# A change to a kernel

A Trainium2 kernel in raw Bass. Each change is traced through the code before it is run; then its result is given, and at the end why.

## The inputs

From the reference program:

~~~python
kernel_name = 'mk_vit_tower_cls_d4_tok_img768_r4_22caa5'
~~~

The reference program's inputs, by name, type and shape:

~~~text
x: float32 [64, 3, 84, 84]
cls_tok: float32 [1, 1, 192]
L0_tok_conv_w: float32 [192, 3, 16, 16]
L0_tok_conv_b: float32 [192]
L0_tok_pos_table: float32 [1024, 192]
L0_attn_qA: float32 [192, 48]
L0_attn_qB: float32 [48, 192]
L0_attn_kA: float32 [192, 48]
L0_attn_kB: float32 [48, 192]
L0_attn_vA: float32 [192, 48]
L0_attn_vB: float32 [48, 192]
L0_attn_o_w: float32 [192, 192]
L0_ffn_gate_w: float32 [192, 32]
L0_ffn_gate_b: float32 [32]
L0_ffn_w1: float32 [32, 192, 768]
L0_ffn_b1: float32 [32, 768]
L0_ffn_w2: float32 [32, 768, 192]
L0_ffn_b2: float32 [32, 192]
L1_attn_qkv_w: float32 [2304, 192]
L1_attn_proj_w: float32 [192, 768]
L1_attn_proj_b: float32 [192]
L1_attn_tab_kv: float32 [30, 64]
L1_attn_tab_kh: float32 [30, 64]
L1_attn_tab_vv: float32 [30, 64]
L1_attn_tab_vh: float32 [30, 64]
L1_ffn_Wg: float32 [192, 8]
L1_ffn_W1: float32 [8, 192, 768]
L1_ffn_b1: float32 [8, 768]
L1_ffn_W2: float32 [8, 768, 192]
L1_ffn_b2: float32 [8, 192]
L2_attn_qkv_w: float32 [576, 192]
L2_attn_proj_w: float32 [192, 192]
L2_attn_proj_b: float32 [192]
L2_attn_rand_matrix: float32 [12, 16, 32]
L2_ffn_ln1_g: float32 [192]
L2_ffn_ln1_b: float32 [192]
L2_ffn_in_w: float32 [576, 192]
L2_ffn_in_b: float32 [576]
L2_ffn_out_w: float32 [192, 192]
L2_ffn_out_b: float32 [192]
L2_ffn_mlp_w1: float32 [192, 768]
L2_ffn_mlp_b1: float32 [768]
L2_ffn_mlp_w2: float32 [768, 192]
L2_ffn_mlp_b2: float32 [192]
L2_ffn_ln2_g: float32 [192]
L2_ffn_ln2_b: float32 [192]
L2_ffn_gate_w: float32 [4, 192]
L2_ffn_gate_b: float32 [4]
L2_ffn_exp_w1: float32 [4, 192, 768]
L2_ffn_exp_b1: float32 [4, 768]
L2_ffn_exp_w2: float32 [4, 768, 192]
L2_ffn_exp_b2: float32 [4, 192]
L3_attn_Wq: float32 [192, 192]
L3_attn_bq: float32 [192]
L3_attn_Wk: float32 [192, 192]
L3_attn_bk: float32 [192]
L3_attn_Wv: float32 [192, 192]
L3_attn_bv: float32 [192]
L3_attn_Wo: float32 [192, 192]
L3_attn_bo: float32 [192]
L3_ffn_g1: float32 [192]
L3_ffn_b1: float32 [192]
L3_ffn_g2: float32 [192]
L3_ffn_b2: float32 [192]
L3_ffn_Wr: float32 [192]
L3_ffn_br: float32 []
L3_ffn_Wq: float32 [192, 192]
L3_ffn_bq: float32 [192]
L3_ffn_Wk: float32 [192, 192]
L3_ffn_bk: float32 [192]
L3_ffn_Wv: float32 [192, 192]
L3_ffn_bv: float32 [192]
L3_ffn_Wo: float32 [192, 192]
L3_ffn_bo: float32 [192]
L3_ffn_Wm: float32 [192, 192]
L3_ffn_bm: float32 [192]
L3_ffn_W1: float32 [192, 768]
L3_ffn_bf1: float32 [768]
L3_ffn_W2: float32 [768, 192]
L3_ffn_bf2: float32 [192]
~~~

## The kernel

This version passes the check below. Parts that the changes do not touch are left out, as marked.

~~~python
import numpy as np
import concourse.bass as bass
from concourse import mybir
from contextlib import ExitStack
F32 = mybir.dt.float32
F32R = mybir.dt.float32r
I32 = mybir.dt.int32
ALU = mybir.AluOpType
ACT = mybir.ActivationFunctionType
AX = mybir.AxisListType
D = 192
DA = 128
DB = D - DA
IMG, SLOT = 64, 26
# ... lines 15 to 28 left out
        self.sem, self.at = sem, at
class Attention:
    def __init__(self, dram, kind, H, d, G, qk, qcol, vcol, C, dve_steps, scale=1.0, bias=None, vb=None, ob=None,
                 no=2, R=96, NC=2, low_rank=False, mix=False):
        self.dram, self.kind, self.H, self.d, self.G = dram, kind, H, d, G
# ... lines 34 to 36 left out
        self.R, self.NC, self.HCH, self.low_rank, self.mix = R, NC, H // NC, low_rank, mix
class Columns:
    def __init__(self, spec):
        self.at, self.n = {}, 0
# ... lines 41 to 43 left out
    def __getitem__(self, name):
        a, w = self.at[name]
        return slice(a, a + w)
    def lo(self, name):
        return self.at[name][0]
SHAPE_COLS = Columns([("ident", 128), ("head16", 6), ("head32", 3), ("head64", 2), ("cos", SLOT), ("sin", SLOT),
# ... lines 50 to 61 left out
def vit_tower(nc, a, out, stop=99):
# ... lines 63 to 71 left out
    with ctx:
# ... lines 73 to 101 left out
        cv = ExitStack()
        pix = sb("pix", [128, PIX // 128, TOK], scope=cv)
        conv_w = sb("conv_w", [128, PIX // 128, D], scope=cv)
        tok0 = sb("tok0", [128, TILES, D], scope=cv)
        conv_row = sb("conv_row", [1, TOK + D], scope=cv)
        cv.close()
        AW, NARROW, MIXED_END = 5760, 2304, 3584
        nr = ExitStack()
        sb("wp_narrow", [128, NARROW], F32R, nr)
        spare = sb("spare", [128, AW - NARROW], scope=nr)
        sb("wp_narrow_low", [128, NARROW], F32R, nr)
        spare_low = sb("spare_low", [128, AW - NARROW], scope=nr)
        nr.close()
        at = ExitStack()
        wp_hi = sb("wp_hi", [128, AW], F32R, at)
        wp_lo = sb("wp_lo", [128, AW], F32R, at)
        xs = sb("xs", [128, 3, 2, 128], F32R, at)
        o_hi = sb("o_hi", [128, 6 * 208], F32R, at)
        o_lo = sb("o_lo", [128, 6 * 208], F32R, at)
        rw = ExitStack()
        wp_raw = sb("wp_raw", [128, AW], scope=rw)
        low = sb("low", [48, 3 * 256 + 5 * D], scope=rw)
        rw.close()
        q_t = sb("q_t", [128, 4 * 424], scope=at)
        k_t = sb("k_t", [128, 4, 416], scope=at)
        k_x = sb("k_x", [128, 12 * 416], scope=at)
        v_x = sb("v_x", [128, 2 * 1536 + 128], scope=at)
        z_t = [sb(f"z_t{j}", [128, 12, SLOT], scope=at) for j in range(2)]
        p_t = [sb(f"p_t{j}", [128, 12, 32], scope=at) for j in range(2)]
        p_x = [sb(f"p_x{j}", [128, 12, 32], scope=at) for j in range(2)]
        o_f = sb("o_f", [128, 6 * 208], scope=at)
        m12 = sb("m12", [128, 4, 12], scope=at)
        rel = [sb(f"rel{j}", [128, 12, 20], scope=at) for j in range(2)]
        rel_p = sb("rel_p", [128, 12, 5, 10], scope=at)
        rel_u = sb("rel_u", [128, 2, 12, 5], scope=at)
        rel_a = sb("rel_a", [128, 12, 32], scope=at)
        at.close()
        bank = [pb(f"bank{j}") for j in range(8)]
# ... lines 140 to 146 stand in the diff
        s["consts_in"].at = s["w_in0"].at = s["w_in1"].at = s["att_in"].at = s["out_done"].at = s["bridge"].at = 0
        s["phase_done"].at = s["conv_in"].at = 0
        phases = []
        def base(**adds):
            b = {k: signals[k].at for k in adds}
            for k, v in adds.items():
                signals[k].at += v
            return b
        def hold(eng):
            eng.sem_inc(s["holds"].sem, 1)
        def chain(eng, sig, n):
            def link(ins):
                ins.then_inc(sig.sem, 1)
                n[0] += 1
                eng.wait_ge(sig.sem, n[0])
            return link
        def beside(phase, *others):
            def in_turn(parts):
                def run_parts(eng):
                    for part in parts:
                        part(eng)
                return run_parts
            all_of = (phase,) + others
            return {kind: in_turn([ph[kind] for ph in all_of if kind in ph]) for kind in
                    ("sync", "tensor", "scalar", "vector", "gpsimd") if any(kind in ph for ph in all_of)}
        def preload(func):
            c = 156 + (ACT.Sqrt, ACT.Exp).index(func) if func in (ACT.Sqrt, ACT.Exp) else 158
            nc.scalar.activation(sml[:, c:c + 1], shp[:, 0:1], func)
        def bc(ap, shape):
            return ap.to_broadcast(shape)
        def conv_phase():
            b = base(job_full=TILES, job_used=TILES)
            def tensor(pe):
                pe.wait_ge(s["conv_in"].sem, 32)
                PC = PIX // 128
                def product(t, c):
                    nc.tensor.matmul(bank[t % 8][:, 0:D], pix[:, c, 128 * t:128 * t + 128], conv_w[:, c, :],
                                     start=c == 0, stop=False)
                def bias(t):
                    nc.tensor.matmul(bank[t % 8][:, 0:D], conv_row[0:1, 128 * t:128 * t + 128],
                                     conv_row[0:1, TOK:TOK + D], start=False, stop=True)\
                        .then_inc(s["job_full"].sem, 1)
# ... lines 189 to 194 left out
                for t in range(8, TILES):
                    pe.wait_ge(s["job_used"].sem, b["job_used"] + t - 7)
# ... lines 197 to 199 left out
            def vector(dve):
                dve.wait_ge(s["consts_in"].sem, 16 * CONSTS)
                for t in range(TILES):
                    dve.wait_ge(s["job_full"].sem, b["job_full"] + t + 1)
                    nc.vector.tensor_tensor(h_tok[:, t, :], bank[t % 8][:, 0:D], tok0[:, t, :],
                                            ALU.add).then_inc(s["job_used"].sem, 1)
            phases.append(dict(tensor=tensor, vector=vector))
        def norm_phase(src, dst, *others):
            b = base(dve_step=2 * TILES + 2, act_step=1, scale_full=1)
# ... lines 209 to 240 left out
        def features_phase(src, *others, ln=None, norm_of=None):
            b = base(t_full=4, t_used=4, dve_step=2 * TILES + 4, root=4, normed=4, hi_full=4, scale_full=4, lo_full=4, hi_step=8 if ln else 0)
# ... lines 243 to 255 left out
            def scalar(act):
# ... lines 257 to 268 left out
                def high(i):
                    t0, n = TBLK[i]
                    act.wait_ge(s["t_full"].sem, b["t_full"] + i + 1)
                    for part in range(2):
                        src_p = banks(i, n)[part]
                        c = slice(128 * t0, 128 * (t0 + n))
# ... lines 275 to 297 left out
            def vector(dve):
# ... lines 299 to 327 left out
                for i, (t0, n) in enumerate(TBLK):
                    dve.wait_ge(s["hi_full"].sem, b["hi_full"] + i + 1)
                    c = slice(128 * t0, 128 * (t0 + n))
# ... lines 331 to 349 left out
        def gates(E, g_col, gb_col, kind):
            steps = {"softmax": 8, "top1": 12, "top2": 24}[kind]
            b = base(dve_step=steps, job_full=6, job_used=4, t_full=TILES, t_used=TILES, act_step=1)
# ... lines 353 to 355 left out
            G = gate[:, :, 0:E]
            def logits(pe):
                pe.wait_ge(s["dve_step"].sem, b["dve_step"] + 2)
                NJ = TOK // 4
                for j in range(4):
                    c = slice(NJ * j, NJ * (j + 1))
                    five(bank[j][0:E, 0:NJ], [gw_hi[:, 0, 0:E], gw_hi[:, 1, 0:E]],
                         [gw_lo[:, 0, 0:E], gw_lo[:, 1, 0:E]], xa_hi[:, c], xa_lo[:, c], xb[:, c], True)\
                        .then_inc(s["job_full"].sem, 1)
                pe.wait_ge(s["job_used"].sem, b["job_used"] + 4)
# ... lines 366 to 373 left out
                ins.then_inc(s["job_full"].sem, 1)
            def turn(pe):
                pe.wait_ge(s["job_full"].sem, b["job_full"] + 6)
# ... lines 377 to 382 left out
            def exponents(act):
                NJ = TOK // 4
                for j in range(4):
                    act.wait_ge(s["job_full"].sem, b["job_full"] + j + 1)
                    nc.scalar.activation(gate_t[0:E, NJ * j:NJ * (j + 1)], bank[j][0:E, 0:NJ], ACT.Identity)\
                        .then_inc(s["job_used"].sem, 1)
# ... lines 389 to 398 left out
            def vector(dve):
# ... lines 400 to 404 left out
                dve.wait_ge(s["job_full"].sem, b["job_full"] + 5)
# ... lines 406 to 449 left out
                dve.sem_inc(s["job_full"].sem, 1)
            return dict(tensor=(logits, turn), scalar=(exponents, keep_turned), vector=vector)
        def expert_weights(E, dram, after):
            b = base(w_split=4 * E, w_in0=16 * ((E + 1) // 2), w_in1=16 * (E // 2))
# ... lines 454 to 476 left out
        def experts_phase(E, dram, b1_col, b2_col, res, func, weights, gating=None):
            b = base(h_full=24 * E, h_act=24 * E, h_split=24 * E, y_full=TILES * (E + 1),
# ... lines 479 to 510 left out
            def tensor(pe):
# ... lines 512 to 525 left out
                def up(e, j, k):
                    t0, nt = BLOCKS[k]
                    c = slice(128 * t0, 128 * (t0 + nt))
                    for m in range(HC):
# ... lines 530 to 532 left out
                        mc = slice(128 * m, 128 * m + 128)
# ... lines 534 to 536 left out
                def down(e, j, k):
                    t0, nt = BLOCKS[k]
                    for t in range(nt):
# ... lines 540 to 544 left out
                        c = slice(128 * t, 128 * t + 128)
# ... lines 546 to 628 left out
        def add_back_phase(res, *others):
            b = base(t_full=TILES, t_used=TILES)
            ident = shp[:, SHAPE_COLS["ident"]]
            def tensor(pe):
                for t in range(TILES):
                    if t >= 8:
                        pe.wait_ge(s["t_used"].sem, b["t_used"] + t - 7)
                    c = slice(128 * t, 128 * t + 128)
# ... lines 637 to 645 left out
        def quantise_phase(x):
            b = base(dve_step=10, t_full=1, job_full=1)
# ... lines 648 to 650 left out
            def tensor(pe):
# ... lines 652 to 655 left out
                nc.tensor.matmul(bank[1][:, 0:1], row[0:1, ROW_COLS["ones"]], one[0:1, :], start=True, stop=True)\
                    .then_inc(s["job_full"].sem, 1)
            def vector(dve):
# ... lines 659 to 664 left out
                dve.wait_ge(s["job_full"].sem, b["job_full"] + 1)
# ... lines 666 to 674 left out
        def route_phase():
            KEEP = max(1, int(round(0.15 * SLOT)))
            b = base(dve_step=9 + 4 * 2 + 4 * 4, job_full=4 + 12, job_used=4 + 12, bridge=112)
# ... lines 678 to 687 left out
            def sync(sp):
                sp.wait_ge(s["phase_done"].sem, 3 * ROUTE[0])
                sp.dma_start(k_x[0:IMG, 1800:1800 + SLOT * SLOT], a["earlier"]).then_inc(s["bridge"].sem, 16)
                sp.wait_ge(s["job_used"].sem, b["job_used"] + 4)
# ... lines 692 to 700 left out
            def tensor(pe):
                pe.wait_ge(s["dve_step"].sem, b["dve_step"] + 2)
                for j in range(4):
                    c = slice(NJ * j, NJ * (j + 1))
                    five(bank[j][0:2, 0:NJ], [gw_hi[:, 0, 0:2], gw_hi[:, 1, 0:2]],
                         [gw_lo[:, 0, 0:2], gw_lo[:, 1, 0:2]], xa_hi[:, c], xa_lo[:, c], xb[:, c], True)\
                        .then_inc(s["job_full"].sem, 1)
                pe.wait_ge(s["bridge"].sem, b["bridge"] + 112)
                for x in range(12):
                    r, j = BROADCAST[x]
                    pe.wait_ge(s["job_used"].sem, b["job_used"] + (4 if x < 4 else x + 1))
                    src = (w_row, s_row, m_row)[r]
                    nc.tensor.matmul(bank[4 + x % 4][:, 0:NJ], row[0:1, ROW_COLS["ones"]],
                                     src[:, NJ * j:NJ * (j + 1)], start=True, stop=True).then_inc(s["job_full"].sem, 1)
            def scalar(act):
                for j in range(4):
                    act.wait_ge(s["job_full"].sem, b["job_full"] + j + 1)
                    nc.scalar.activation(s_row[:, NJ * j:NJ * (j + 1)], bank[j][0:1, 0:NJ], ACT.Sigmoid,
                                         bias=row[0:1, ROW_COLS.lo("L3_br"):ROW_COLS.lo("L3_br") + 1])\
                        .then_inc(s["job_used"].sem, 1)
            def vector(dve):
# ... lines 722 to 744 left out
                for x in range(12):
                    r, j = BROADCAST[x]
                    dve.wait_ge(s["job_full"].sem, b["job_full"] + 4 + x + 1)
                    p = bank[4 + x % 4][:, 0:NJ]
                    c = slice(NJ * j, NJ * (j + 1))
                    mc = slice(NJ // SLOT * j, NJ // SLOT * (j + 1))
                    if r == 0:
                        nc.vector.tensor_tensor(o_f[:, 0:NJ], feat[:, 0, c], p, ALU.mult)
                        link(nc.vector.tensor_tensor(o_f[:, NJ:2 * NJ], feat[:, 1, c], p, ALU.mult))
                        nc.vector.tensor_reduce(pool[:, :, mc], o_f[:, 0:2 * NJ].rearrange(
                            "p (c m t) -> p c m t", c=2, t=SLOT), AX.X, ALU.add).then_inc(s["job_used"].sem, 1)
                        dve.wait_ge(s["job_used"].sem, b["job_used"] + 4 + x + 1)
                        link(nc.vector.memset(sml[:, 140:141], 0.0))
                    elif r == 1:
# ... lines 759 to 763 left out
                        t.then_inc(s["job_used"].sem, 1)
                        dve.wait_ge(s["job_used"].sem, b["job_used"] + 4 + x + 1)
                        link(nc.vector.tensor_tensor(feat[:, :, c], feat[:, :, c], o_f[:, 0:2 * NJ].rearrange(
                            "p (c n) -> p c n", c=2), ALU.add))
                    else:
                        nc.vector.tensor_copy(mask_b[:, c], p)
                        nc.vector.tensor_copy(mask_row[:, c], p[0:1, :])
                        nc.vector.tensor_scalar(o_f[:, 0:NJ], p, -1.0, 1.0, ALU.mult, ALU.add)\
                            .then_inc(s["job_used"].sem, 1)
                        dve.wait_ge(s["job_used"].sem, b["job_used"] + 4 + x + 1)
# ... lines 774 to 788 left out
        def attention_weights(cfg, after):
            cols = 2 * cfg.C + (cfg.no + (2 if cfg.mix else 0)) * D
            low_rank = cfg.low_rank
            b = base(att_in=32 if low_rank else 16, att_hi=1, att_ready=1, pool_step=1, lo_full=0, job_full=10 if low_rank else 0,
                     job_used=10 if low_rank else 0)
# ... lines 794 to 803 left out
            def tensor(pe):
# ... lines 805 to 808 left out
                for m in range(5):
                    f = (0, 0, 1, 1, 2)[m]
                    for k in range(2):
                        n = 2 * m + k
                        if n >= 4:
                            pe.wait_ge(s["job_used"].sem, b["job_used"] + n - 3)
                        nc.tensor.matmul(bank[n % 4][:, 0:D], low[:, 256 * f + 128 * k:256 * f + 128 * k + 128],
                                         low[:, 768 + D * m:768 + D * m + D], start=True, stop=True)\
                            .then_inc(s["job_full"].sem, 1)
            def scalar(act):
                for m in range(5 if low_rank else 0):
                    for k in range(2):
                        n = 2 * m + k
                        act.wait_ge(s["job_full"].sem, b["job_full"] + n + 1)
                        c = k * cfg.C + D * m
                        nc.scalar.activation(wp_raw[:, c:c + D], bank[n % 4][:, 0:D], ACT.Identity)\
                            .then_inc(s["job_used"].sem, 1)
                act.wait_ge(s["att_in"].sem, b["att_in"] + (32 if low_rank else 16))
                if low_rank:
                    act.wait_ge(s["job_used"].sem, b["job_used"] + 10)
# ... lines 829 to 839 left out
        def attention_phase(cfg):
            G, R, NC, HCH, H, d, no = cfg.G, cfg.R, cfg.NC, cfg.HCH, cfg.H, cfg.d, cfg.no
            NI, n = IMG // (4 * G), 4 * G * SLOT
            QW = n + 8
            W = H * d
            halves = 2 if W > 512 else 1
            HH, WH = H // halves, W // halves
# ... lines 847 to 867 left out
            PROJECTED = {"+qk": qk_order, "+k": qk_order[:half], "+q": qk_order[half:]}
            def jobs_of(steps):
                jobs = []
                for step in steps:
                    name, g = (step, 0) if isinstance(step, str) else step
                    if name in PROJECTED:
                        jobs += [("qk", y) for y in PROJECTED[name]]
                    elif name in ("+fq", "+fk"):
                        jobs += [(name[1:], c) for c in range(4)]
                    elif name in ("+v", "v"):
                        jobs += [(name, (g, v)) for v in range(halves)]
                    elif name == "+scores" and rel_kind:
                        jobs.append(("rel", g))
                    elif name == "mass":
                        jobs.append(("mass", g))
                    elif name == "out":
                        jobs += [("out", 0), ("out", 1)]
                return jobs
            def is_next(step):
                return (step if isinstance(step, str) else step[0])[0] == "+"
            first_steps = [step for step in order if is_next(step)]
            last_steps = [step for step in order if not is_next(step)]
            J, JA = len(jobs_of(order)), len(jobs_of(first_steps))
            class Body:
                def __init__(self, steps, i, j0):
                    self.steps, self.i, self.j0 = steps, i, j0
                    self.first, self.last = steps is first_steps, steps is last_steps
                    self.at = {job: j0 + y for y, job in enumerate(jobs_of(steps))}
                def nth(self, name):
                    return self.at[name]
            all_bodies = [Body(first_steps, -1, 0)] + [Body(order, i, JA + J * i) for i in range(NI - 1)]
            all_bodies.append(Body(last_steps, NI - 1, JA + J * (NI - 1)))
            def v_job(t):
                i, g = divmod(t, G)
                if ("v", (g, 0)) in all_bodies[i + 1].at:
                    return all_bodies[i + 1].nth(("v", (g, halves - 1)))
                return all_bodies[i].nth(("+v", (g, halves - 1)))
            def bodies(eng, run):
# ... lines 906 to 912 stand in the diff
            heads = shp[0:R, SHAPE_COLS[{16: "head16", 32: "head32", 64: "head64"}[cfg.R // HCH]]]
            def w_part(w, k, c0, m):
                return w[:, k * cfg.C + c0:k * cfg.C + c0 + m]
            def w_pair(w, c0, m):
                return [w_part(w, 0, c0, m), w_part(w, 1, c0, m)]
            def qcols(c):
                return slice(c * QW, c * QW + n)
            def wo(w, k, c0):
                return w[:, 2 * cfg.C + k * D + c0:2 * cfg.C + k * D + c0 + 128]
            def bank_of(x):
                return bank[6 + x % 2]
            q_turned = spare[0:R, 0:2 * n]
            k_feat = spare[0:R, 0:4 * n]
            squares = spare[0:R, 4 * n:8 * n]
            mixed = wp_hi[:, NARROW:NARROW + 3 * n].rearrange("p (c n) -> p c n", c=3)
            k_flat = k_feat if cfg.kind == "performer" else k_t[0:R, :, :].rearrange("p c n -> p (c n)")
            rel_table = k_x[:, 2560:2816]
            rel_mass = [k_x[:, 2816 + 384 * j:3200 + 384 * j] for j in range(2)]
            def k_chunk(c):
                return k_flat[:, n * c:n * c + n]
            p_bd = [n_tok[:, :, :].rearrange("p t d -> p (t d)")[:, 104 * H * j:104 * H * (j + 1)]
                    .rearrange("p (h n) -> p h n", n=104) for j in range(2)]
            def spots(j, at, copies, copy_step, heads, step):
                part = v_x[:, 1536 * j + at:1536 * j + at + 1]
                return bass.AP(part.tensor, part.offset, [part.ap[0], [copy_step, copies], [step, heads], [1, d]])
            def gpsimd(pool):
                nc.gpsimd.memset(n_tok[:, :, :], 0.0).then_inc(s["bd_zero"].sem, 1)
                if rel_kind:
                    nc.gpsimd.memset(rel_table, 0.0).then_inc(s["rel_table"].sem, 1)
                    pool.wait_ge(s["rel_table"].sem, b["rel_table"] + 1)
                    for k in range(4):
                        nc.gpsimd.tensor_copy(rel_table[32 * k:32 * k + 20, 64 * k:64 * k + 64],
# ... lines 945 to 956 stand in the diff
                def job(body, name):
                    pe.wait_ge(s["job_used"].sem, b["job_used"] + body.nth(name) - 1)
                    return bank_of(body.at[name])
                def scores(body, i, g):
                    t = G * i + g
                    pe.wait_ge(s_free.sem, s_free_at + t - 1)
                    if g == 0:
                        pe.wait_ge(s["k_done"].sem, b["k_done"] + i + 1)
                        last = ("fq", 3) if cfg.kind == "performer" else ("qk", qk_order[-1])
                        pe.wait_ge(s["job_used"].sem, b["job_used"] + body.nth(last) + 1)
                    o = bank[4 + g % 2]
                    for im in range(4):
                        m = SLOT * (4 * g + im)
                        for c in range(NC):
                            kx = k_x[0:R, c * HCH * n:(c + 1) * HCH * n].rearrange("p (h n) -> p h n", n=n)
                            w = HCH * SLOT
                            ins = nc.tensor.matmul(o[32 * im:32 * im + 32, c * w:(c + 1) * w],
                                                   q_t[0:R, c * QW + m:c * QW + m + 32], kx[:, :, m:m + SLOT],
                                                   start=True, stop=True)
                    ins.then_inc(s["s_full"].sem, 1)
                def rel_scores(body, g):
                    o = job(body, ("rel", g))
                    for im in range(4):
                        m = SLOT * (4 * g + im)
                        for c in range(NC):
                            ins = nc.tensor.matmul(o[32 * im:32 * im + 32, 40 * c:40 * c + 40],
                                                   q_t[0:R, c * QW + m:c * QW + m + 32],
                                                   dat[0:R, DATA_COLS["tabk"]], start=True, stop=True)
                    ins.then_inc(s["job_full"].sem, 1)
                def mass(body, g):
                    pe.wait_ge(s["px_full"].sem, b["px_full"] + G * body.i + g + 1)
                    o = job(body, ("mass", g))
                    for k in range(3):
                        ins = nc.tensor.transpose(o[:, 128 * k:128 * k + 128],
                                                  rel_a[:, 4 * k:4 * k + 4, :].rearrange("p h s -> p (h s)"),
                                                  shp[:, SHAPE_COLS["ident"]])
                    ins.then_inc(s["job_full"].sem, 1)
                def values(body, g):
# ... lines 995 to 1000 stand in the diff
                    for v in range(halves):
                        pe.wait_ge(s["av_used"].sem, b["av_used"] + halves * t + v - 3)
                        ob = bank[halves * g + v]
                        if no == 2:
                            for c, hs in enumerate((range(H * 2 // 3), range(H * 2 // 3, H))):
                                for h in hs:
                                    ins = product(ob[:, 104 * c:104 * c + 104], h, h == hs[0], h == hs[-1])
                        else:
                            if v == 0:
                                pe.wait_ge(s["rel_table"].sem, b["rel_table"] + 5)
                                pe.wait_ge(s["job_used"].sem, b["job_used"] + body.nth(("mass", g)) + 1)
                            for k in range(3):
                                c, p = divmod(3 * v + k, 2)
                                o = ob[:, 104 * k:104 * k + 104]
                                product(o, 2 * (3 * v + k), True, False)
                                product(o, 2 * (3 * v + k) + 1, False, False)
                                part = rel_mass[g][:, 128 * c:128 * c + 128].rearrange("p (b s) -> p b s", s=32)
                                ins = nc.tensor.matmul(o, rel_table[:, 128 * p:128 * p + 128], part[:, :, 0:SLOT],
                                                       start=False, stop=True)
                        ins.then_inc(s["av_full"].sem, 1)
                def projections(body, ys):
                    m = bass.ds(n * (body.i + 1), n)
                    for y in ys:
                        o = job(body, ("qk", y))
                        c0 = cfg.qcol(y)
                        hold(pe)
                        five(o[0:R, 0:n], w_pair(wp_hi, c0, R), w_pair(wp_lo, c0, R), xa_hi[:, m], xa_lo[:, m],
                             xb[:, m], True).then_inc(s["job_full"].sem, 1)
                def features(body, f):
                    first = 0 if f == "fq" else 2
                    pe.wait_ge(s["qk_ready"].sem, b["qk_ready"] + 2 * (body.i + 1) + (1 if f == "fk" else 2))
                    for c in range(4):
                        o = job(body, (f, c))[0:96, 0:n]
                        r0 = DATA_COLS.lo("rand") + D * (c // 2) + 96 * (c % 2)
                        h0 = SHAPE_COLS.lo("halfnorm") + 96 * (c % 2)
                        nc.tensor.matmul(o, dat[0:96, r0:r0 + 96], k_t[0:96, first + c // 2, 0:n],
                                         start=True, stop=False)
                        q0 = n * (first + c // 2)
                        nc.tensor.matmul(o, shp[0:96, h0:h0 + 96], squares[:, q0:q0 + n],
                                         start=False, stop=True).then_inc(s["job_full"].sem, 1)
                def value_projection(body, name, g):
                    t = G * (body.i + (name == "+v")) + g
                    pe.wait_ge(s["staged"].sem, b["staged"] + 3 * (t + 1))
                    for v in range(halves):
                        o = job(body, (name, (g, v)))[:, 0:WH]
                        c0 = cfg.vcol + WH * v
                        five(o, w_pair(wp_hi, c0, WH), w_pair(wp_lo, c0, WH), xs[:, 0, t % 2, :], xs[:, 1, t % 2, :],
                             xs[:, 2, t % 2, :], False).then_inc(s["job_full"].sem, 1)
                def project_out(body):
                    pe.wait_ge(s["o_split"].sem, b["o_split"] + body.i + 1)
                    for k in range(2):
# ... lines 1052 to 1062 left out
                        else:
                            for f in range(no):
                                fc = slice(n * f, n * f + n)
# ... lines 1066 to 1069 left out
                        ins.then_inc(s["job_full"].sem, 1)
# ... lines 1071 to 1092 left out
            def scalar(act):
                act.wait_ge(s["att_ready"].sem, ready)
                act.wait_ge(s["bd_zero"].sem, b["bd_zero"] + 1)
                def job(body, name):
                    act.wait_ge(s["job_full"].sem, b["job_full"] + body.nth(name) + 1)
                    return bank_of(body.at[name])
                def projections(body, ys):
                    if cfg.kind != "performer":
                        act.wait_ge(s["k_done"].sem, b["k_done"] + body.i + 1)
                    for y in ys:
                        kind, c = qk[y]
                        p = job(body, ("qk", y))[0:R, 0:n]
                        if cfg.kind == "performer":
                            ins = nc.scalar.activation(k_t[0:R, y, 0:n], p, ACT.Identity,
                                                       scale=float(cfg.d) ** -0.25)
                            ins.then_inc(s["job_used"].sem, 1)
# ... lines 1109 to 1113 left out
                            ins = nc.scalar.activation(dst, p, ACT.Identity, bias=dat[0:R, col:col + 1])
                        else:
                            ins = nc.scalar.activation(dst, p, ACT.Identity)
                        ins.then_inc(s["job_used"].sem, 1)
                    if cfg.kind == "performer":
                        act.wait_ge(s["job_used"].sem, b["job_used"] + body.nth(("qk", qk_order[-1])) + 1)
                        for y in (2, 3, 0, 1):
                            ins = nc.scalar.activation(squares[:, n * y:n * y + n], k_t[0:R, y, 0:n], ACT.Square)
                            if y in (3, 1):
                                ins.then_inc(s["qk_ready"].sem, 1)
                def features(body, f):
                    if f == "fk":
                        act.wait_ge(s["k_done"].sem, b["k_done"] + body.i + 1)
                    for c in range(4):
                        dst = q_t[0:96, qcols(c)] if f == "fq" else k_chunk(c)
                        nc.scalar.activation(dst, job(body, (f, c))[0:96, 0:n], ACT.Exp)\
                            .then_inc(s["job_used"].sem, 1)
                def value_projection(body, name, g):
                    t = G * (body.i + (name == "+v")) + g
                    j = g % 2
                    for v in range(halves):
                        p = job(body, (name, (g, v)))[:, 0:WH]
                        if v == 0 and t > 1:
                            act.wait_ge(s["av_full"].sem, b["av_full"] + halves * (t - 1))
                        if no == 2:
                            low_heads = H * 2 // 3
                            ph = p.rearrange("p (u h d) -> p u h d", u=1, d=d)
                            nc.scalar.activation(spots(j, 0, 1, 0, low_heads, 128 + d), ph[:, :, 0:low_heads, :],
                                                 ACT.Identity)
                            ins = nc.scalar.activation(spots(j, 128 * low_heads, 2, 64, H - low_heads, 128 + d),
                                                       ph[:, :, low_heads:H, :].to_broadcast([128, 2, H - low_heads, d]),
                                                       ACT.Identity)
                        else:
                            ph = p.rearrange("p (k u d) -> p u k d", u=2, d=d)
                            ins = nc.scalar.activation(spots(j, 768 * v, 2, 192, 3, 256), ph, ACT.Identity)
                        ins.then_inc(s["job_used"].sem, 1)
                def blocks(body, g):
                    t = G * body.i + g
# ... lines 1152 to 1158 stand in the diff
                    ins.then_inc(s["bd_full"].sem, 1)
                def mass(body, g):
                    nc.scalar.activation(rel_mass[g], job(body, ("mass", g))[:, 0:384], ACT.Identity)\
                        .then_inc(s["job_used"].sem, 1)
                def rel_scores(body, g):
                    nc.scalar.activation(rel[g][:, :, :].rearrange("p h r -> p (h r)"),
                                         job(body, ("rel", g))[:, 0:240], ACT.Identity)\
                        .then_inc(s["job_used"].sem, 1)
                def exponents(i, g):
                    t = G * i + g
                    act.wait_ge(s["z_full"].sem, b["z_full"] + t + 1)
                    act.wait_ge(s["px_full"].sem, b["px_full"] + t - 1)
                    nc.scalar.activation(p_t[g % 2][:, 0:H, 0:SLOT], z_t[g % 2][:, 0:H, :],
                                         ACT.Exp, scale=cfg.scale).then_inc(s["p_full"].sem, 1)
                def values(body, g):
                    t = G * body.i + g
                    if g == 0:
                        act.wait_ge(s["o_split"].sem, b["o_split"] + body.i)
                    m = no // halves
                    o4 = o_f[:, 0:no * n].rearrange("p (c g n) -> p c g n", c=no, g=G)
                    for v in range(halves):
                        act.wait_ge(s["av_full"].sem, b["av_full"] + halves * t + v + 1)
                        src = bank[halves * g + v][:, 0:104 * m].rearrange("p (c n) -> p c n", c=m)
                        dst = o4[:, v * m:v * m + m, g, :]
                        if cfg.vb:
                            for c in range(no):
                                col = DATA_COLS.lo(cfg.vb) + c
                                ins = nc.scalar.activation(dst[:, c], src[:, c], ACT.Identity,
                                                           bias=dat[:, col:col + 1])
                        else:
                            ins = nc.scalar.activation(dst, src, ACT.Identity)
                        ins.then_inc(s["av_used"].sem, 1)
                def project_out(body):
                    for k in range(2):
                        o = job(body, ("out", k))[:, 0:n]
                        hold(act)
                        dst = feat[:, k, bass.ds(n * body.i, n)]
                        if cfg.ob:
# ... lines 1197 to 1200 left out
                        ins.then_inc(s["job_used"].sem, 1)
                def steps(body):
                    exps = cfg.kind in ("softmax", "rel", "causal")
                    for step in body.steps:
# ... lines 1205 to 1211 left out
                        elif name == "bd":
                            blocks(body, g)
# ... lines 1214 to 1226 left out
            def vector(dve):
# ... lines 1228 to 1232 left out
                def spread(body):
                    if cfg.kind == "causal":
                        dve.wait_ge(s["job_used"].sem, b["job_used"] + body.nth(("qk", qk_order[-1])) + 1)
# ... lines 1236 to 1244 left out
                    for c in range(NC):
                        last = ("fk", c) if cfg.kind == "performer" else ("qk", qk.index(("k", c)))
                        dve.wait_ge(s["job_used"].sem, b["job_used"] + body.nth(last) + 1)
# ... lines 1248 to 1251 left out
                    ins.then_inc(s["k_done"].sem, 1)
                n3 = [128, H, SLOT]
                def shift(body, i, g):
                    t = G * i + g
                    j = g % 2
                    sc = bank[4 + j][:, 0:H * SLOT].rearrange("p (h s) -> p h s", s=SLOT)
                    z = z_t[j][:, 0:H, :]
                    mx = m12[:, j, 0:H]
                    dve.wait_ge(s["s_full"].sem, b["s_full"] + t + 1)
                    if cfg.kind == "performer":
                        dve.wait_ge(s["px_full"].sem, b["px_full"] + t - 1)
                        nc.vector.tensor_scalar(p_t[j][:, 0:H, 0:SLOT], sc, 1.0 / (2 * d), None, ALU.mult)\
                            .then_inc(s["s_used"].sem, 1)
                        return
                    if cfg.kind == "log2":
                        link(nc.vector.tensor_reduce(mx, sc, AX.X, ALU.max))
                        link(nc.vector.tensor_scalar(mx, mx, LOG2E, None, ALU.mult))
                        nc.vector.scalar_tensor_tensor(z, sc, LOG2E, bc(mx.unsqueeze(2), n3), ALU.mult,
                                                       ALU.subtract).then_inc(s["s_used"].sem, 1)
                        dve.wait_ge(s["s_used"].sem, b["s_used"] + t + 1)
                        zf, zi = (k_t[:, 2 + v, 0:H * SLOT].rearrange("p (h s) -> p h s", s=SLOT)
# ... lines 1273 to 1279 left out
                        bits = rel_p[:, :, :, :].rearrange("p h a c -> p (h a c)")[:, 0:H * SLOT]\
# ... lines 1281 to 1283 left out
                        dve.wait_ge(s["px_full"].sem, b["px_full"] + t - 1)
                        nc.vector.scalar_tensor_tensor(p_t[j][:, 0:H, 0:SLOT], zf, 1.0, bits, ALU.add,
                                                       ALU.mult).then_inc(s["p_full"].sem, 1)
                        return
                    dve.wait_ge(s["p_full"].sem, b["p_full"] + t - 1)
                    src = sc
                    if cfg.kind == "causal":
                        mask = shp[:, SHAPE_COLS["causal"]].unsqueeze(1).to_broadcast(n3)
                        nc.vector.tensor_tensor(z, sc, mask, ALU.add).then_inc(s["s_used"].sem, 1)
                        dve.wait_ge(s["s_used"].sem, b["s_used"] + t + 1)
                        src = z
                    if cfg.kind == "rel":
                        dve.wait_ge(s["job_used"].sem, b["job_used"] + body.nth(("rel", g)) + 1)
                        rl = rel[j]
                        for v, ind in enumerate(("relv", "relh")):
                            pr = rel_p[:, :, :, :]
                            tb = rl[:, :, 10 * v:10 * v + 10].unsqueeze(2).to_broadcast([128, 12, 5, 10])
                            im = shp[:, SHAPE_COLS[ind]].rearrange("p (a r) -> p a r", r=10).unsqueeze(1)\
                                .to_broadcast([128, 12, 5, 10])
                            link(nc.vector.tensor_tensor(pr, tb, im, ALU.mult))
# ... lines 1304 to 1310 left out
                        nc.vector.tensor_tensor(z4, s4, rel_u[:, 0, :, :].unsqueeze(3).to_broadcast(g4),
                                                ALU.add).then_inc(s["s_used"].sem, 1)
                        dve.wait_ge(s["s_used"].sem, b["s_used"] + t + 1)
                        link(nc.vector.tensor_tensor(z4, z4, rel_u[:, 1, :, :].unsqueeze(2).to_broadcast(g4),
                                                     ALU.add))
                        src = z
                    link(nc.vector.tensor_reduce(mx, src, AX.X, ALU.max))
                    nc.vector.tensor_tensor(z, src, bc(mx.unsqueeze(2), n3), ALU.subtract)\
                        .then_inc(s["z_full"].sem, 1)
                def normalise(body, g):
                    t = G * body.i + g
                    j = g % 2
                    p = p_t[j][:, 0:H, 0:SLOT]
                    sm = m12[:, 2 + j, 0:H]
                    if cfg.kind == "performer":
                        dve.wait_ge(s["s_used"].sem, b["s_used"] + t + 1)
                    else:
                        dve.wait_ge(s["p_full"].sem, b["p_full"] + t + 1)
                    link(nc.vector.tensor_reduce(sm, p, AX.X, ALU.add))
                    if cfg.kind == "performer":
                        link(nc.vector.tensor_scalar(sm, sm, 1e-12, None, ALU.max))
                    link(nc.vector.reciprocal(sm, sm))
                    link(nc.vector.tensor_tensor(p, p, bc(sm.unsqueeze(2), n3), ALU.mult))
                    if cfg.kind == "rel":
                        if g == 0:
                            if body.i:
                                dve.wait_ge(s["av_full"].sem, b["av_full"] + halves * t)
                        else:
                            dve.wait_ge(s["job_full"].sem, b["job_full"] + body.nth(("mass", 0)) + 1)
                        hold(dve)
                        pk = p[:, :, 1:SLOT].rearrange("p h (a c) -> p h a c", c=5)
                        nc.vector.tensor_reduce(rel_u[:, 0, :, :], pk, AX.X, ALU.add)
                        link(nc.vector.tensor_reduce(rel_u[:, 1, :, :], pk.rearrange("p h a c -> p h c a"),
                                                     AX.X, ALU.add))
                        for v, ind in enumerate(("relv", "relh")):
                            pr = rel_p[:, :, :, :].rearrange("p h a c -> p h (a c)")\
                                .rearrange("p h (r k) -> p h r k", k=5)
                            pu = rel_u[:, v, :, :].unsqueeze(2).to_broadcast([128, 12, 10, 5])
                            im = shp[:, SHAPE_COLS[ind]].rearrange("p (a r) -> p r a", r=10).unsqueeze(1)\
                                .to_broadcast([128, 12, 10, 5])
                            link(nc.vector.tensor_tensor(pr, pu, im, ALU.mult))
                            link(nc.vector.tensor_reduce(rel_a[:, :, 10 * v:10 * v + 10], pr, AX.X, ALU.add))
                        for v in range(2):
# ... lines 1354 to 1359 stand in the diff
                def split_result(body):
                    i = body.i
                    dve.wait_ge(s["av_used"].sem, b["av_used"] + halves * G * (i + 1))
                    if cfg.mix:
                        of3 = o_f[:, 0:2 * n].rearrange("p (c n) -> p c n", c=2)
                        link(nc.vector.tensor_tensor(of3, of3, mask_b[:, bass.ds(n * i, n)].unsqueeze(1)
                                                     .to_broadcast([128, 2, n]), ALU.mult))
                        hold(dve)
                        nc.vector.tensor_copy(mixed[:, 0, :], feat[:, 0, bass.ds(n * i, n)])
                        link(nc.vector.tensor_copy(mixed[:, 2, :], feat[:, 1, bass.ds(n * i, n)]))
                        nc.vector.tensor_tensor(mixed[:, 1, :], feat[:, 0, bass.ds(n * i, n)],
                                                mixed[:, 0, :].bitcast(F32), ALU.subtract)
                        nc.vector.tensor_tensor(mixed[64:128, 2, :], feat[64:128, 1, bass.ds(n * i, n)],
                                                mixed[64:128, 2, :].bitcast(F32), ALU.subtract)
                    link(nc.vector.tensor_copy(o_hi[:, 0:no * n], o_f[:, 0:no * n]))
                    if no == 2:
                        nc.vector.tensor_tensor(o_hi[64:128, n:2 * n], o_f[64:128, n:2 * n],
                                                o_hi[64:128, n:2 * n].bitcast(F32), ALU.subtract)
                    m = n if no == 2 else no * n
                    nc.vector.tensor_tensor(o_lo[:, 0:m], o_f[:, 0:m], o_hi[:, 0:m].bitcast(F32), ALU.subtract)\
                        .then_inc(s["o_split"].sem, 1)
                def steps(body):
                    if not body.first:
                        k[0], k[1] = k[2] + C * body.i, 0
                    for step in dve_order:
                        name, g = (step, 0) if isinstance(step, str) else step
                        if is_next(step):
                            if body.last:
                                continue
                            if name == "+spread":
                                spread(body)
                            else:
                                shift(body, body.i + 1, g)
                        elif body.first:
                            continue
                        elif name == "normalise":
                            normalise(body, g)
                        elif name == "shift":
# ... lines 1398 to 1405 left out
            for name, uses in (("s_used", cfg.kind != "softmax"), ("z_full", cfg.kind in ("softmax", "rel", "causal")),
                               ("p_full", cfg.kind != "performer"),
                               ("qk_ready", cfg.kind == "performer")):
# ... lines 1409 to 1412 left out
        std = dict(H=12, d=16, G=4, qk=qk4, qcol=lambda x: 96 * x, vcol=2 * D, C=3 * D)
# ... lines 1414 to 1653 left out
    arrays["earlier"] = np.tile((t[None, :] < t[:, None]).astype(f).reshape(1, -1), (IMG, 1))
# ... lines 1655 to 1668 left out
~~~

## The check

Each version is built for the chip and then run in the instruction-level simulator with its race detector on. The run must end, and the outputs must be finite and agree with the reference within bounds. A version can fail by a data race, a semaphore race, a deadlock, NaN or inf, wrong values, a read of memory that it has not written, or a refusal by the build. The simulator fills memory that was never written with NaN and refuses most reads of bytes that still belong to an earlier tile.

## Change 1, to the kernel above

~~~diff
--- before.py
+++ after.py
@@ -140,7 +140,7 @@
         pix_in = [ctx.enter_context(nc.semaphore(f"pix_in{c}")) for c in range(PIX // 128)]
         names = ["consts_in", "conv_in", "phase_done", "dve_step", "act_step", "pool_step",
                  "w_in0", "w_in1", "w_split", "h_full", "h_act", "h_split", "y_full", "y_used", "att_in",
-                 "job_full", "job_used", "staged", "bd_zero", "bd_full", "qk_ready", "s_full", "s_used", "z_full", "p_full",
+                 "job_full", "job_used", "staged", "bd_zero", "bd_full", "bd_low", "qk_ready", "s_full", "s_used", "z_full", "p_full",
                  "px_full", "av_full", "av_used", "t_full", "t_used", "out_done", "bridge", "k_done",
                  "o_split", "it_dve", "holds", "root", "normed", "hi_full", "scale_full", "lo_full", "hi_step", "rel_table", "att_hi", "att_ready"]
         s = {n: signal(n) for n in names}
@@ -906,7 +906,7 @@
                 for body in all_bodies:
                     run(body)
             C = cfg.dve_steps
-            b = base(job_full=J * NI, job_used=J * NI, staged=3 * 16, bd_zero=1, bd_full=16, k_done=NI, s_full=16, s_used=16, z_full=16,
+            b = base(job_full=J * NI, job_used=J * NI, staged=3 * 16, bd_zero=1, bd_full=16, bd_low=16, k_done=NI, s_full=16, s_used=16, z_full=16,
                      p_full=16, px_full=16, av_full=16 * halves, av_used=16 * halves, o_split=NI, it_dve=C * NI,
                      qk_ready=2 * NI, rel_table=5 * rel_kind)
             s_free, s_free_at = (s["z_full"], b["z_full"]) if cfg.kind == "softmax" else (s["s_used"], b["s_used"])
@@ -945,12 +945,29 @@
                                               dat[32 * k:32 * k + 20, DATA_COLS["tabv"]])\
                             .then_inc(s["rel_table"].sem, 1)
                     pool.wait_ge(s["rel_table"].sem, b["rel_table"] + 5)
-                for t in range(16):
+                def stage(t):
                     if t > 1:
                         pool.wait_ge(s["job_full"].sem, b["job_full"] + v_job(t - 2) + 1)
                     for p, x in enumerate((xa_hi, xa_lo, xb)):
                         o = xs[:, p, t % 2, :].rearrange("p (m s) -> p m s", s=32)[:, :, 0:SLOT]
-                        nc.gpsimd.tensor_copy(o, x[:, 104 * t:104 * t + 104].rearrange("p (m s) -> p m s", s=SLOT))                            .then_inc(s["staged"].sem, 1)
+                        nc.gpsimd.tensor_copy(o, x[:, 104 * t:104 * t + 104].rearrange("p (m s) -> p m s", s=SLOT))\
+                            .then_inc(s["staged"].sem, 1)
+                def blocks(t):
+                    pool.wait_ge(s["px_full"].sem, b["px_full"] + t + 1)
+                    if t > 1:
+                        pool.wait_ge(s["av_full"].sem, b["av_full"] + halves * (t - 1))
+                    for im in (2, 3):
+                        r = slice(32 * im, 32 * im + 32)
+                        ins = nc.gpsimd.tensor_copy(p_bd[t % 2][r, :, SLOT * im:SLOT * im + SLOT],
+                                                    p_x[t % 2][r, 0:H, 0:SLOT])
+                    ins.then_inc(s["bd_low"].sem, 1)
+                stage(0)
+                stage(1)
+                pool.wait_ge(s["bd_zero"].sem, b["bd_zero"] + 1)
+                for t in range(16):
+                    blocks(t)
+                    if t < 14:
+                        stage(t + 2)
             ready = s["att_ready"].at
             def tensor(pe):
                 pe.wait_ge(s["att_ready"].sem, ready)
@@ -995,6 +1012,7 @@
                     t = G * body.i + g
                     pe.wait_ge(s["job_used"].sem, b["job_used"] + v_job(t) + 1)
                     pe.wait_ge(s["bd_full"].sem, b["bd_full"] + t + 1)
+                    pe.wait_ge(s["bd_low"].sem, b["bd_low"] + t + 1)
                     def product(o, h, start, stop):
                         x0 = 1536 * (g % 2) + 128 * h
                         return nc.tensor.matmul(o, v_x[:, x0:x0 + 128], p_bd[g % 2][:, h, :], start=start, stop=stop)
@@ -1152,7 +1170,7 @@
                     act.wait_ge(s["px_full"].sem, b["px_full"] + t + 1)
                     if t > 1:
                         act.wait_ge(s["av_full"].sem, b["av_full"] + halves * (t - 1))
-                    for im in range(4):
+                    for im in range(2):
                         r = slice(32 * im, 32 * im + 32)
                         ins = nc.scalar.activation(p_bd[g % 2][r, :, SLOT * im:SLOT * im + SLOT],
                                                    p_x[g % 2][r, 0:H, 0:SLOT], ACT.Identity)
@@ -1354,6 +1372,7 @@
                             link(nc.vector.tensor_tensor(rel_a[:, :, 10 * v:10 * v + 1],
                                                          rel_a[:, :, 10 * v:10 * v + 1], p[:, :, 0:1], ALU.add))
                     dve.wait_ge(s["bd_full"].sem, b["bd_full"] + t - 1)
+                    dve.wait_ge(s["bd_low"].sem, b["bd_low"] + t - 1)
                     nc.vector.transpose(p_x[j][:, 0:H, :].rearrange("p h s -> p (h s)"),
                                         p_t[j][:, 0:H, :].rearrange("p h s -> p (h s)"))\
                         .then_inc(s["px_full"].sem, 1)
~~~

### Trace

1. The hunks in order.
- Hunk 1 adds the semaphore `bd_low` to `names`.
- Hunk 2 adds `bd_low=16` to `base(...)` of `attention_phase`.
- Hunk 3 wraps GpSimd's staging of `xs` in `stage(t)` and adds a GpSimd `blocks(t)`. It copies `p_x[t % 2]` rows 64:128 into `p_bd[t % 2]`, waits on `px_full`, `av_full` and `bd_zero`, and increments `bd_low`. The order is stage 0, stage 1, then `blocks(t)`, `stage(t + 2)`.
- Hunk 4 makes TensorE `values` wait on `bd_low >= b + t + 1`.
- Hunk 5 cuts ScalarE `blocks` to `im` 0 and 1, rows 0:64.
- Hunk 6 makes VectorE `normalise` wait on `bd_low >= b + t - 1` before the transpose into `p_x[j]`.

2. Counts. `t = G * body.i + g` covers `NI * G = IMG / 4 = 16` values, 0 to 15. GpSimd runs `for t in range(16): blocks(t)`, with one `bd_low` increment each, 16 in all. That equals `bd_low=16`, so the base of the next attention phase is exact. `staged` gets stages 0, 1 and `t + 2` for t = 0..13, which is 16 stages of 3, matching `3 * 16`. The increment is unconditional, like `bd_full`.

3. Operands and slots. `p_bd` is a view of `n_tok` and `p_x` is an `sb` tensor. `n_tok` is already memset by GpSimd, and no new operand is a `bank`. Both sides have shape [32, H, 26] and start at partition 64 or 96. Do `t % 2` and `g % 2` name the same slot? `std` has `G=4`, and for even G, `(G*i + g) % 2 = g % 2`: t = 5 is i = 1, g = 1, slot 1. The other configurations are left out; `bank[halves * g + v]` and `rel_mass[g]` with two entries suggest G = 2 for the wide layers, also even. For im = 2 the columns are 52:78 and for im = 3 they are 78:104, inside the 104 of each head. Together with ScalarE's 0:26 and 26:52 the four diagonal blocks are all still written.

4. First writers. `p_bd` off-diagonal bytes come from `nc.gpsimd.memset(n_tok[:, :, :], 0.0).then_inc(bd_zero)`. The Trainium skill, "GPSIMD Engine Reference", warns that consecutive Pool instructions are no barrier between cores and need a wait on the producer's completion semaphore. The line `pool.wait_ge(s["bd_zero"].sem, b["bd_zero"] + 1)` stands before `blocks(0)` and supplies exactly that. `p_x[t % 2]` is written by the transpose that increments `px_full`; `blocks(t)` waits for `b + t + 1`, so t = 0 needs 1 and t = 15 needs 16.

5. Reuse of `p_bd`. `blocks(t)` overwrites slot `t % 2`, last read by TensorE `values(t - 2)`. The wait is `av_full >= b + halves * (t - 1)`. With halves = 2 and t = 2 this is 2, both halves of `values(0)`; at t = 15 it is 28, the end of `values(13)`. TensorE's read of the new rows at t waits on `bd_low >= b + t + 1`. ScalarE and GpSimd write disjoint partitions, 0:64 and 64:128.

6. Is one increment on the last copy enough? `ins.then_inc(s["bd_low"].sem, 1)` sits on the im = 3 copy (partitions 96:128); the im = 2 copy (64:96) carries none. The same skill page says an instruction completes only when all eight cores report done, idle cores included, and that each core starts the next instruction after finishing its share of the previous one. The cores owning 64:96 therefore answer for im = 3 only after their share of im = 2. The two copies touch disjoint partitions in source and destination, so neither reads the other's output. That the response also covers drained writes of the earlier copy is not stated outright; this stays the thinnest point.

7. Reuse of `p_x`. The transpose at t overwrites `p_x[j]`, last read by both `blocks(t - 2)`. `bd_low >= b + t - 1` means blocks 0..t-2 are done: t = 2 needs 1, t = 15 needs 14. At t = 0 and 1 the targets are `b - 1` and `b`, meant to pass at once. In the first attention phase b is 0 and the target is -1, the same arithmetic as the `bd_full` line above it; how `wait_ge` treats it lies outside the printed lines. Can different increments meet a `bd_low` wait? All come from one engine, each behind its own `px_full` wait, and `blocks(t - 1)` cannot pass `blocks(t - 2)` in the queue. `blocks(t)` itself needs the transpose at t, so the count cannot run ahead of the waiter.

8. Reuse of `xs`. `stage(t)` keeps `job_full >= b + v_job(t - 2) + 1`, and TensorE keeps `staged >= b + 3 * (t + 1)`. No wait left with the old loop; ScalarE `blocks` keeps both its waits, and its last copy (im = 1) still carries `bd_full`.

9. The new coupling. `stage(t + 2)` now comes after `blocks(t)`, so TensorE's value projection of t + 2 needs `px_full(t)` and `av_full` of `values(t - 2)`. Does a cycle form? A deadlock needs the projection of t + 2 to stand, on TensorE or through the job ring, ahead of something `px_full(t)` needs. The list `order` is left out, so the test uses the printed waits. ScalarE `value_projection` at t + 2 waits `av_full >= b + halves * (t + 1)`, the end of `values(t)`. On TensorE the projection of t + 2 could still be issued up to two jobs early, since `job` waits only on `job_used >= nth - 1`. `px_full(t)` needs `scores(t)` on TensorE, `shift`, `exponents` on ScalarE and `normalise`. ScalarE runs the same `body.steps`. If the `v` step of t + 2 preceded `exponents(t)` there, ScalarE would block on `values(t)`, which needs `px_full(t)`, and the passing kernel would hang. If it preceded `scores(t)` in the common order, it would also precede `exponents(t)`, with the same result. So the projection of t + 2 follows both in the passing order.

10. The rel kind. `normalise(g = 1)` waits on `job_full` of `("mass", 0)`, and `shift` on `job_used` of `("rel", g)`. If projection t + 2 with t odd stood before `mass(0)` on TensorE, the job numbering would put its ScalarE evacuation before the evacuation of `mass(0)`. That evacuation needs `values(t)`, hence `px_full(t)`, hence `mass(0)` produced on TensorE. `values` at `v == 0` waits on `job_used` of `("mass", g)`, and `values(t - 1)` comes before `values(t)`, so the old code would have hung too. The `av_full` wait at g = 0 is `values(t - 1)`, which must precede projection t + 1's evacuation already. For performer and log2, which have no `exponents`, ScalarE `blocks(t)` must precede the evacuation of t + 2, as `values(t)` needs `bd_full`. In the common order that puts `scores(t)` ahead as well.

11. The other direction. `blocks(t)` follows `stage(t + 1)`, which waits on the projection of t - 1 at TensorE. `values(t)` already waits on `job_used` of `v_job(t)`, a later job. The transpose at t + 2 needs `blocks(t)`, hence projection t - 1, and already needed `bd_full(t)`, which for t > 1 follows `values(t - 2)`; projection t - 1 could only be late if placed after work of t + 2, which no printed line shows. In the first body only `+v` steps appear; a third one would hang ScalarE on `av_full`, so stages 0 and 1 suffice there.

12. Weighing. Counts match, every new read has a writer and a wait, and no cycle follows from the printed waits. The riskiest new access is TensorE's read of `p_bd` rows 64:96, written by a GpSimd copy without its own increment; `pe.wait_ge(s["bd_low"].sem, b["bd_low"] + t + 1)` on the following copy closes it. A deadlock through the unprinted `order` is the remaining possibility. The version is expected to pass.

Verdict before the run: it passes the check (chance of passing: 82 in 100).

### Result

The version failed with a data race.

~~~text
RaceCondition: Serialization hazard (Pool instruction with Q7 core 0 reading SBUF partitions 64-79 then Pool instruction with Q7 core 4 reading SBUF partitions 64-79): the earlier instruction is Pool instruction #22 and engine Pool is only synchronized with Pool instructions through #21 when the current instruction issues; two Q7 cores both reading, or both writing, the same 16 SBUF partitions at the same time can corrupt data and hang the Pool engine (seen on trn2 hardware). Make the Pool engine wait for the earlier instruction's completion before it issues the current one.
Earlier instruction:
I-247 :  PL TensorCopy wait:S[px_full]>=65 out=[dt.float32@n_tok_set+159796:[[2496, 32], [104, 6], [1, 26]]] in=[dt.float32@p_x0_set+24576:[[384, 32], [32, 6], [1, 26]]] 
Current instruction:
I-250 :  PL TensorCopy wait:S[job_full]>=96 out=[dt.float32r@xs_set:[[768, 128], [32, 4], [1, 26]]] in=[dt.float32r@xa_hi_set+208:[[1672, 128], [1, 104]]]  update:S[staged]++1
~~~

## Trying a fix

The earlier instruction, I-247 (Pool #22, waiting `px_full` >= 65), is the im = 2 copy of `blocks(0)`. It reads `p_x0` from partition 64, so its core 0 serves 64-79. The current one, I-250 (waiting `job_full` >= 96), is the first copy of `stage(2)`: it spans 128 partitions, so core 4 serves 64-79. The change puts `stage(t + 2)` straight after `blocks(t)`, and that `job_full` wait concerns `xs`, not the block copies. Pool is synchronized only through #21. A repair can make Pool wait on `bd_low` for `blocks(t - 2)` before `stage(t)`. The same slip stands in reverse: `blocks(t)` after `stage(t + 1)` needs `staged` at 3 * min(t + 2, 16). A last wait for 16 covers whatever full-width Pool work follows `blocks(15)`.

~~~diff
--- before.py
+++ after.py
@@ -949,4 +949,5 @@
                     if t > 1:
                         pool.wait_ge(s["job_full"].sem, b["job_full"] + v_job(t - 2) + 1)
+                        pool.wait_ge(s["bd_low"].sem, b["bd_low"] + t - 1)
                     for p, x in enumerate((xa_hi, xa_lo, xb)):
                         o = xs[:, p, t % 2, :].rearrange("p (m s) -> p m s", s=32)[:, :, 0:SLOT]
@@ -954,4 +955,5 @@
                             .then_inc(s["staged"].sem, 1)
                 def blocks(t):
+                    pool.wait_ge(s["staged"].sem, b["staged"] + 3 * min(t + 2, 16))
                     pool.wait_ge(s["px_full"].sem, b["px_full"] + t + 1)
                     if t > 1:
@@ -969,4 +971,5 @@
                     if t < 14:
                         stage(t + 2)
+                pool.wait_ge(s["bd_low"].sem, b["bd_low"] + 16)
             ready = s["att_ready"].at
             def tensor(pe):
~~~

`stage(2)` now waits for `bd_low` 1 and `stage(15)` for 14, so both copies of the preceding `blocks` are complete; `blocks(0)` waits for `staged` 6 and `blocks(14)` for 48. Every new wait counts increments already issued by Pool, so none adds a cycle and no total changes. The im = 2 and im = 3 copies need no wait between them, since their partitions differ. What remains is a fault further on, hidden by the first message, or one resting on the left-out `order`. Chance of passing: 82 in 100.

The patched version passed the check.

The run confirms that the patched version passes; it was not run on a chip. The patch cures the fault and keeps the split between ScalarE and GpSimd. It gives up the overlap of GpSimd's staging copies with its block copies. No run tested the `staged` wait or the closing `bd_low` wait alone. That "the same slip stands in reverse" is not shown: the message reports only the forward pair and counts Pool as synchronized through #21, the last copy of `stage(1)`, directly before `blocks(0)`. The printed waits alone do not order `stage(t + 1)` before `blocks(t)` for every t. The closing wait rests on a guess at left-out GpSimd work after `blocks(15)`.

## Why change 1 failed

The rule comes from the message: two Q7 cores must not both read, or both write, the same 16 partitions at once, even in different tensors. In the passing kernel, the offset `rel_table` copies were protected by `pool.wait_ge(s["rel_table"].sem, b["rel_table"] + 5)`; the staging copies all spanned the full width. By the message, the overlap can corrupt data or hang the engine on trn2. No chip run of this kernel is shown.

The trace in hindsight. Step 6 wrote "The cores owning 64:96 therefore answer for im = 3 only after their share of im = 2". It assumed fixed core ownership, which the message contradicts for a copy starting at partition 64. The completion order that it drew still holds, since cores 0 and 1 serve both copies. It also compared only the two block copies.

No step checked `blocks(t)` against its other queue neighbour, `stage(t + 2)`, for partitions that two cores read at once. Step 8 checked `xs` for address reuse only, and step 9 treated that adjacency as a deadlock question. In the failing version GpSimd never waits on `bd_low` or `staged`. The `rel_table` + 5 wait, placed between offset copies and staging, was the visible hint.

Step 12 was therefore wrong to call TensorE's read of rows 64:96 the riskiest access and a deadlock through `order` the remaining possibility: the open fault was between GpSimd's own instructions.

Step 7's "b is 0 and the target is -1" is not supported by the printed lines: `.at = 0` is set there only for listed signals, and `bd_low` is not among them. In the phase of I-247 the base of `px_full` is 64, which four earlier phases of 16 would also give; that the listed signals are set to 0 explicitly makes a non-zero starting base for the others likely.

To carry over. When GpSimd compute instructions start at different partitions, count the Q7 cores from each start partition. Where two instructions both read, or both write, the same 16 partitions with different cores, the earlier one must be known complete before the later one issues, through a wait on its own semaphore, through a chain of waits that implies it, or through an explicit drain. This holds in both directions and even when the tensors differ.
